# A change to a kernel

A Trainium2 kernel in raw Bass. Each change is traced through the code before it is run; then its result is given, and at the end why.

## The inputs

From the reference program:

~~~python
kernel_name = 'mk_vit_tower_cls_d1_tok_img768_r4_0b9cc5'
~~~

The reference program's inputs, by name, type and shape:

~~~text
x: float32 [16, 3, 96, 96]
cls_tok: float32 [1, 1, 192]
L0_tok_ln_gamma: float32 [3840]
L0_tok_ln_beta: float32 [3840]
L0_tok_W: float32 [192, 3840]
L0_tok_b: float32 [192]
L0_attn_wq: float32 [192, 192]
L0_attn_wk: float32 [192, 192]
L0_attn_wv: float32 [192, 192]
L0_attn_wo: float32 [192, 192]
L0_ffn_Wg: float32 [8, 192]
L0_ffn_bg: float32 [8]
L0_ffn_Wqkv: float32 [576, 192]
L0_ffn_bqkv: float32 [576]
L0_ffn_Wproj: float32 [192, 192]
L0_ffn_bproj: float32 [192]
L0_ffn_A: float32 [8, 16, 192]
L0_ffn_ba: float32 [8, 16]
L0_ffn_Bm: float32 [8, 576, 16]
L0_ffn_bb: float32 [8, 576]
~~~

## The kernel

This version passes the check below. Parts that the changes do not touch are left out, as marked.

~~~python
from contextlib import ExitStack
import concourse.bass as bass
from concourse import mybir
from concourse.alu_op_type import AluOpType as ALU
F32 = mybir.dt.float32
F32R = mybir.dt.float32r
BF16 = mybir.dt.bfloat16
U32 = mybir.dt.uint32
ACT = mybir.ActivationFunctionType
AX_X = mybir.AxisListType.X
P = 128
IMG = 16
CH = 3
GRID = 6
ROWS = 2 * GRID
WINS = GRID + 1
NPATCH = GRID * GRID
SEQ = NPATCH + 1
DIM = 192
HEADS = 12
HD = DIM // HEADS
EXP = 8
RANK = 16
TILES = IMG // 2
SLOT = 64
PDIM = 16 * 16 * 5 * CH
LN_EPS = 1e-5
LIN = DIM + EXP + 1
KB = DIM - P + EXP + 1
HCELLS = IMG // 2 * ROWS * WINS
HALF = IMG // 2 * NPATCH
PAIR = 4 * HD
SMAX_SCALE = HD ** -0.5
C_ID = 0
C_SELW = C_ID + P
C_SELB = C_SELW + P
C_STACK = C_SELB + P
C_COS = C_STACK + 64
C_SIN = C_COS + HD
C_TOK = C_SIN + HD
C_NTOK = C_TOK + 1
C_ONE = C_NTOK + 1
C_W0 = C_ONE + 1
C_W1 = C_W0 + 1
C_SELS = C_W1 + 1
C_IOTA = C_SELS + 2
C_HALF = C_IOTA + EXP
C_MEAN = C_HALF + TILES
C_MASK = C_MEAN + 1
C_N = C_MASK + 6 * SEQ
L_QKV1 = 0
L_O1 = L_QKV1 + 2 * 3 * DIM
L_QKV2 = L_O1 + 2 * DIM
L_AR = L_QKV2 + 3 * 3 * DIM
L_P2 = L_AR + 2 * (P + EXP)
L_BAR = L_P2 + 2 * DIM
L_BP = L_BAR + P + EXP
L_N = L_BP + DIM
def vit_tower(nc, x, tokw, tokgb, lnb, cls, lw, con, out):
    with ExitStack() as ctx:
        def sb(name, shape, dt=F32):
            return ctx.enter_context(nc.sbuf_tensor(name, shape, dt))
        def sem(name):
            return ctx.enter_context(nc.semaphore(name))
# ... lines 65 to 70 left out
        wg = sb("wg", [P, 2, 10, DIM])
        ws = sb("ws", [P, CH, 8, 3 * P], F32R)
        gb = sb("gb", [P, CH * 10, 2])
        brow = sb("brow", [1, DIM + P])
        clsT = sb("clsT", [P, 2])
        cn = sb("cn", [P, C_N])
        mk = sb("mk", [P, P + 6 * SEQ], BF16)
        lws = sb("lws", [P, L_N])
        eT = sb("eT", [P, 2, TILES, P])
        rows = sb("rows", [P, DIM])
        wmean = sb("wmean", [P, DIM])
        stT = sb("stT", [P, TILES, P])
        bmrep = sb("bmrep", [P, DIM])
# ... lines 84 to 92 left out
        hal = sb("hal", [P, P + EXP])
        rt = sb("rt", [P, 8, EXP])
        rti = sb("rti", [P, EXP], U32)
        hw = sb("hw", [P, P])
        rc = win[:, 0, 0:2].rearrange("p a (g d) -> p (a g) d", d=HD)
        rs = win[:, 0, 2:4].rearrange("p a (g d) -> p (a g) d", d=HD)
        qr = sb("qr", [P, 2, 24, 32])
        vs = sb("vs", [P, 2, HEADS, 32])
        qT = sb("qT", [P, 2, 3, P])
        kT = sb("kT", [P, 2, 3, P])
        pr = sb("pr", [P, 6, 2, SLOT])
        mx = sb("mx", [P, HEADS])
        pT = sb("pT", [P, 6, 2, SLOT])
        rec = sb("rec", [P, 2, HEADS])
        oT = sb("oT", [P, 2, P])
        pso = ctx.enter_context(nc.psum_tensor("pso", [P, 2, 512], F32))
        ppt = ctx.enter_context(nc.psum_tensor("ppt", [P, 2, 512], F32))
        bank = [pso[:, 0, :], pso[:, 1, :], ppt[:, 0, :], ppt[:, 1, :]]
        bank += [ctx.enter_context(nc.psum_tensor(f"bank{i}", [P, 512], F32)) for i in range(4, 8)]
        ident = cn[:, C_ID:C_ID + P]
        identb = mk[:, 0:P]
        maskb = mk[:, P:P + 6 * SEQ]
        d_x = [[sem(f"d_x{c}_first"), sem(f"d_x{c}_rest")] for c in range(CH)]
        d_w = [[sem(f"d_w{c}_outer"), sem(f"d_w{c}_centre")] for c in range(CH)]
        d_gb, d_cn, d_misc, d_lw, d_out = sem("d_gb"), sem("d_cn"), sem("d_misc"), sem("d_lw"), sem("d_out")
        v_fill = sem("v_fill")
        v_wg = sem("v_wg")
        v_xl = sem("v_xl")
# ... lines 121 to 127 left out
        v_mv = sem("v_mv")
        v_xn = sem("v_xn")
        v_rope = sem("v_rope")
        g_qr = sem("g_qr")
        g_bias = sem("g_bias")
        a_kt = sem("a_kt")
        a_qr = sem("a_qr")
        v_p = sem("v_p")
# ... lines 136 to 144 left out
        a_xt = sem("a_xt")
        a_v = sem("a_v")
# ... lines 147 to 152 left out
        g_fill = sem("g_fill")
# ... lines 154 to 169 left out
        p_o = sem("p_o")
        p_pr = sem("p_pr")
        p_ar = sem("p_ar")
        p_hw = sem("p_hw")
        block = ctx.enter_context(nc.Block())
        UNITS = 2 * TILES
        def cells_of(h):
            return slice(h * HCELLS, (h + 1) * HCELLS)
        def x_bank(u):
            return bank[7 if u < TILES else 4]
        @block.sync
        def _(sp):
            sp.dma_start(gb[:], tokgb).then_inc(d_gb, 16)
            for c in range(CH):
# ... lines 184 to 188 left out
                if c == 1:
                    sp.dma_start(cn[:], con).then_inc(d_cn, 16)
            sp.dma_start(brow[:], lnb).then_inc(d_misc, 16)
            sp.dma_start(clsT[:], cls).then_inc(d_misc, 16)
# ... lines 193 to 196 left out
            sp.wait_ge(d_out, 16 * TILES)
        @block.gpsimd
        def _(pool):
            nc.gpsimd.memset(qr[:], 0.0).then_inc(g_fill, 1)
            nc.gpsimd.memset(pr[:], 0.0).then_inc(g_fill, 1)
            nc.gpsimd.memset(pT[:], 0.0).then_inc(g_fill, 1)
            nc.gpsimd.memset(vs[:], 0.0).then_inc(g_fill, 1)
            nc.gpsimd.memset(xn[:], 1.0).then_inc(g_fill, 1)
            pool.wait_ge(d_cn, 16)
            nc.gpsimd.tensor_copy(mk[:, 0:P], cn[:, C_ID:C_ID + P])
            nc.gpsimd.tensor_copy(mk[:, P:P + 6 * SEQ], cn[:, C_MASK:C_N]).then_inc(g_fill, 1)
            for c in range(2):
                for h in range(2):
                    pool.wait_ge(d_x[c][h], 16)
            nc.gpsimd.tensor_tensor(xsum[:], xin[:, 0], xin[:, 1], ALU.add).then_inc(g_sum, 1)
            pool.wait_ge(a_sq, 2)
            nc.gpsimd.tensor_tensor(xsq[:, 1], xsq[:, 0], xsq[:, 1], ALU.add).then_inc(g_sum, 1)
            for h in range(2):
                pool.wait_ge(d_x[2][h], 16)
            pool.wait_ge(g_sum, 1)
            nc.gpsimd.tensor_tensor(xsum[:], xsum[:], xin[:, 2], ALU.add).then_inc(g_sum, 1)
            pool.wait_ge(a_sq, 3)
            pool.wait_ge(g_sum, 2)
            nc.gpsimd.tensor_tensor(xsq[:, 1], xsq[:, 1], xsq[:, 0], ALU.add).then_inc(g_sum, 1)
            pool.wait_ge(v_var, 1)
            nc.gpsimd.tensor_tensor(st[:, 3, :], st[:, 2, :], cn[:, C_HALF:C_HALF + TILES], ALU.pow).then_inc(g_rstd0, 1)
            def root(u):
                pool.wait_ge(v_mv, u + 1)
                if u >= 2:
                    pool.wait_ge(v_xn, u - 1)
                nc.gpsimd.tensor_tensor(mv[:, u % 2, 3:4], mv[:, u % 2, 2:3], cn[:, C_HALF:C_HALF + 1],
                                        ALU.pow).then_inc(g_rstd, 1)
            def rotate(u):
                h = HD // 2
                pool.wait_ge(v_rope, u + 1)
                if u >= 2:
                    pool.wait_ge(p_kt, u - 1)
                nc.gpsimd.tensor_tensor(qr[:, u % 2, :, 0:h], rc[:, :, 0:h], rs[:, :, h:HD], ALU.subtract)
                nc.gpsimd.tensor_tensor(qr[:, u % 2, :, h:HD], rc[:, :, h:HD], rs[:, :, 0:h], ALU.add).then_inc(g_qr, 1)
            def add_bias(u):
                pool.wait_ge(v_xn, u + 1)
                pool.wait_ge(d_lw, 16)
                nc.gpsimd.tensor_tensor(hid[:, u % TILES, :], hid[:, u % TILES, :], lws[:, L_BP:L_BP + DIM],
                                        ALU.add).then_inc(g_bias, 1)
            root(0)
            for u in range(UNITS):
# ... lines 243 to 249 left out
        def _(act):
            for h in range(2):
                act.dma_start(xin[:, 0, cells_of(h)], x[:, 0, cells_of(h)]).then_inc(d_x[0][h], 16)
            def x_high(c):
                for h in range(2):
                    cells = cells_of(h)
                    act.wait_ge(d_x[c][h], 16)
                    nc.scalar.activation(xh[:, c, cells], xin[:, c, cells], ACT.Copy).then_inc(a_xh, 1)
            def w_high(c, part):
                k = slice(4 * part, 4 * part + 4)
                act.wait_ge(v_wg, 2 * c + part + 1)
                nc.scalar.activation(ws[:, c, k, 0:P], wg[:, c % 2, k, 0:P], ACT.Copy)
                nc.scalar.activation(ws[:, c, k, 2 * P:2 * P + 64], wg[:, c % 2, k, P:DIM], ACT.Copy).then_inc(a_wh, 1)
            def square(c):
                if c == 2:
                    act.wait_ge(g_sum, 2)
                nc.scalar.activation(xsq[:, c % 2], xin[:, c], ACT.Square).then_inc(a_sq, 1)
# ... lines 267 to 277 left out
            for i in range(2):
                nc.scalar.activation(
                    stT[:, 4 * i:4 * i + 4, :].rearrange("p t (s q) -> p t s q", s=2)[:, :, :, 0:NPATCH],
                    bank[5 + i][:, 0:HALF].rearrange("p (t s q) -> p t s q", t=4, s=2), ACT.Copy).then_inc(a_stT, 1)
            def embed_evac(i):
                act.wait_ge(p_emb, i + 1)
                nc.scalar.activation(
                    eT[:, 0, 4 * i:4 * i + 4, :].rearrange("p t (s q) -> p t s q", s=2)[:, :, :, 0:NPATCH],
                    bank[2 * i][:, 0:HALF].rearrange("p (t s q) -> p t s q", t=4, s=2), ACT.Copy).then_inc(a_eT, 1)
            def xt_evac(u):
                act.wait_ge(p_xt, u + 1)
                if u >= 1:
                    act.wait_ge(p_v, u)
                b = x_bank(u)
                nc.scalar.activation(xT[0:64, 1, :], b[0:64, P:2 * P], ACT.Copy)
                nc.scalar.activation(xT[:, 0, :], b[:, 0:P], ACT.Copy).then_inc(a_xt, 1)
            def router_exp(u):
                act.wait_ge(v_lg, u - TILES + 1)
                nc.scalar.activation(rt[:, 2, :], rt[:, 1, :], ACT.Exp, accum_out=rt[:, 3, 0:1]).then_inc(a_re, 1)
            def hw_evac(u):
                act.wait_ge(p_hw, u - TILES + 1)
                nc.scalar.activation(xwT[0:KB, :], bank[5][0:KB, P:2 * P], ACT.Copy)
                nc.scalar.activation(hwT[:], bank[5][:, 0:P], ACT.Copy).then_inc(a_hw, 1)
            def qr_evac(u):
                act.wait_ge(p_qk, u + 1)
                act.wait_ge(p_kt, u - 1)
                nc.scalar.activation(qr[:, u % 2, :, 0:HD], bank[6][:, 0:2 * DIM].rearrange("p (g d) -> p g d", d=HD),
                                     ACT.Copy).then_inc(a_qr, 1)
            def v_evac(u):
                act.wait_ge(g_fill, 4)
                act.wait_ge(p_v, u + 1)
                if u >= 2:
                    act.wait_ge(p_o, u - 1)
                v = vs[:, u % 2].rearrange("p (n s) d -> p n (s d)", s=2)
                for s in range(2):
                    at = s * (32 + HD)
                    e = nc.scalar.activation(v[:, :, at:at + HD], bank[7][:, 0:DIM].rearrange(
                        "p (n s d) -> p n s d", s=2, d=HD)[:, :, s, :], ACT.Copy)
                e.then_inc(a_v, 1)
            def qkt_evac(u):
                act.wait_ge(p_qt, u + 1)
                if u >= 2:
                    act.wait_ge(p_s, u - 1)
                nc.scalar.activation(qT[:, u % 2].rearrange("p b t -> p (b t)"), bank[5][:, 0:3 * P],
                                     ACT.Copy).then_inc(a_qt, 1)
                act.wait_ge(p_kt, u + 1)
                nc.scalar.activation(kT[:, u % 2].rearrange("p b t -> p (b t)"), bank[6][:, 0:3 * P],
                                     ACT.Copy).then_inc(a_kt, 1)
            def exps(u):
                act.wait_ge(v_p, u + 1)
                nc.scalar.activation(pr[:, :, :, 0:SEQ], pr[:, :, :, 0:SEQ], ACT.Exp, scale=SMAX_SCALE).then_inc(a_e, 1)
            def pt_evac(u):
                act.wait_ge(g_fill, 3)
                act.wait_ge(p_pt, u + 1)
                if u >= 1:
                    act.wait_ge(p_o, u)
                nc.scalar.activation(pT[:].rearrange("p (y b) s q -> p y (b s) q", y=2)[:, :, :, 0:SEQ],
                                     ppt[:, :, 0:3 * P].rearrange("p y (g q) -> p y g q", q=SLOT)[:, :, :, 0:SEQ],
                                     ACT.Copy).then_inc(a_pt, 1)
            def o_evac(u):
                act.wait_ge(p_o, u + 1)
                if u >= 1:
                    act.wait_ge(p_pr, u)
                for k, n in ((0, P), (1, 64)):
                    e = nc.scalar.activation(oT[0:n, k, :].rearrange("p (i q) -> p i q", i=2),
                                             ppt[0:n, :, SLOT * k:SLOT * k + SLOT], ACT.Copy)
                e.then_inc(a_ot, 1)
            embed_evac(0)
# ... lines 346 to 368 left out
        def _(dve):
            made = [0]
            def mark(ins):
                ins.then_inc(v_self, 1)
                made[0] += 1
                return made[0]
            def after(n):
                dve.wait_ge(v_self, n)
# ... lines 377 to 397 left out
            def w_low(c, part):
                k = slice(4 * part, 4 * part + 4)
                dve.wait_ge(a_wh, 2 * c + part + 1)
                nc.vector.tensor_tensor(ws[:, c, k, P:2 * P], wg[:, c % 2, k, 0:P], ws[:, c, k, 0:P].bitcast(F32),
                                        ALU.subtract)
                nc.vector.tensor_tensor(ws[:, c, k, 2 * P + 64:3 * P], wg[:, c % 2, k, P:DIM],
                                        ws[:, c, k, 2 * P:2 * P + 64].bitcast(F32), ALU.subtract).then_inc(v_wl, 1)
            def x_low(c):
                dve.wait_ge(a_xh, 2 * c + 2)
                nc.vector.tensor_tensor(xl[:, c], xin[:, c], xh[:, c].bitcast(F32), ALU.subtract).then_inc(v_xl, 1)
            w_scale(0, 0)
            nc.vector.memset(eT[:, 0], 0.0).then_inc(v_fill, 1)
# ... lines 410 to 435 left out
            after(m)
            nc.vector.tensor_scalar(st[:, 2, :], st[:, 5, :], 0.0, LN_EPS, ALU.max, ALU.add).then_inc(v_var, 1)
            def embed_low(i):
                dve.wait_ge(p_emb, i + 1)
                nc.vector.tensor_copy(cl[:, 1, 4 * i:4 * i + 4, :, 0:NPATCH],
                                      bank[2 * i + 1][:, 0:HALF].rearrange("p (t s q) -> p t s q", t=4, s=2)).then_inc(v_eT, 1)
# ... lines 442 to 447 left out
            def token(u):
                dve.wait_ge(p_ht, u + 1)
                m = mark(nc.vector.scalar_tensor_tensor(hid[:, u, :], bank[5][:, 0:DIM], st[:, 6, u:u + 1],
                                                        bmrep[:], ALU.mult, ALU.add))
                after(m)
            def stats(u):
                if u >= TILES:
                    dve.wait_ge(v_h, u - TILES + 1)
                m = mark(nc.vector.bn_stats(bns[:, u % 2, :], hid[:, u % TILES, :]))
                after(m)
                m = mark(nc.vector.bn_aggr(mv[:, u % 2, 0:2], bns[:, u % 2, :]))
                after(m)
                nc.vector.tensor_scalar(mv[:, u % 2, 2:3], mv[:, u % 2, 1:2], LN_EPS, None, ALU.add).then_inc(v_mv, 1)
            def normalise(u):
                if u == 0:
                    dve.wait_ge(g_fill, 5)
                dve.wait_ge(g_rstd, u + 1)
                if u >= 2:
                    dve.wait_ge(p_xt, u - 1)
                if u >= TILES + 2:
                    dve.wait_ge(p_hw, u - TILES - 1)
                nc.vector.tensor_scalar(xn[:, u % 2, 0:DIM], hid[:, u % TILES, :], mv[:, u % 2, 0:1],
                                        mv[:, u % 2, 3:4], ALU.subtract, ALU.mult).then_inc(v_xn, 1)
            def rope(u):
                if u == 0:
                    dve.wait_ge(g_fill, 1)
                else:
                    dve.wait_ge(g_qr, u)
                dve.wait_ge(p_qk, u + 1)
                src = bank[6][:, 0:2 * DIM].rearrange("p (g d) -> p g d", d=HD)
                cos = cn[:, C_COS:C_COS + HD].unsqueeze(1).to_broadcast([P, 24, HD])
                sin = cn[:, C_SIN:C_SIN + HD].unsqueeze(1).to_broadcast([P, 24, HD])
                nc.vector.tensor_tensor(rc, src, cos, ALU.mult)
                nc.vector.tensor_tensor(rs, src, sin, ALU.mult).then_inc(v_rope, 1)
            def softmax_shift(u):
                dve.wait_ge(g_fill, 2)
                dve.wait_ge(p_s, u + 1)
                if u >= 1:
                    dve.wait_ge(p_pt, u)
                s = pso[:, :, 0:6 * SEQ].rearrange("p y (g k) -> p y g k", k=SEQ)
                m = mark(nc.vector.tensor_reduce(mx[:].rearrange("p (y g) -> p y g", y=2), s, AX_X, ALU.max))
                after(m)
                nc.vector.tensor_tensor(
                    pr[:].rearrange("p (y b) i k -> p y (b i) k", y=2)[:, :, :, 0:SEQ], s,
                    mx[:].rearrange("p (y g) -> p y g", y=2).unsqueeze(3).to_broadcast([P, 2, 6, SEQ]),
                    ALU.subtract).then_inc(v_p, 1)
            def divide(u):
                dve.wait_ge(a_e, u + 1)
                e = pr[:, :, :, 0:SEQ].rearrange("p g i k -> p (g i) k")
                m = mark(nc.vector.tensor_reduce(rec[:, 0, :], e, AX_X, ALU.add))
                after(m)
                m = mark(nc.vector.reciprocal(rec[:, 1, :], rec[:, 0, :]))
                after(m)
                nc.vector.tensor_tensor(e, e, rec[:, 1, :].unsqueeze(2).to_broadcast([P, HEADS, SEQ]),
                                        ALU.mult).then_inc(v_pn, 1)
            def residual(u):
                t = u % TILES
                dve.wait_ge(p_pr, u + 1)
                if u >= TILES:
                    dve.wait_ge(g_bias, u - TILES + 1)
                nc.vector.tensor_tensor(hid[:, t, :], hid[:, t, :], bank[4][:, 0:DIM],
                                        ALU.add).then_inc(v_h, 1)
            def router(u):
                n = u - TILES
# ... lines 512 to 519 left out
                after(m)
                nc.vector.tensor_scalar(rt[:, 1, :], lg, rt[:, 0, 0:1], None, ALU.subtract).then_inc(v_lg, 1)
                m = mark(nc.vector.max_index(rti[:], rt[:, 0, :], lg))
                after(m)
# ... lines 524 to 565 left out
        def _(pe):
            xhv = xh[:].rearrange("p c (i r m) -> p c i r m", r=ROWS, m=WINS)
            xlv = xl[:].rearrange("p c (i r m) -> p c i r m", r=ROWS, m=WINS)
            def cells(a):
                i0, i1 = (1, GRID) if a == 0 else (0, GRID - 1) if a == 3 else (0, GRID)
                r0 = 2 * i0 - 1 + a
                return i0, i1, slice(r0, r0 + 2 * (i1 - i0) - 1, 2)
            def moving(v, a, half, ih):
                return v[:, 8 * ih:8 * ih + 8, cells(a)[2], half:half + GRID]
            def patches(b, a):
                i0, i1, _ = cells(a)
                return b[:, 0:HALF].rearrange("p (n i j) -> p n i j", i=GRID, j=GRID)[:, :, i0:i1, :]
            pe.wait_ge(v_fill, 1)
            pe.wait_ge(d_gb, 16)
            def row_sums(c):
                pe.wait_ge(d_w[c][0], 16)
                pe.wait_ge(d_w[c][1], 16)
                for k in range(10):
                    n = 10 * c + k
                    g = n % 4
                    mm = pe.matmul(bank[4][32 * g:32 * g + 2, 0:DIM], gb[:, n, :], win[:, c, k, :],
                                   start=(n < 4), stop=(n >= CH * 10 - 4), tile_position=(0, 32 * g))
                return mm
            HIGH = ((0, xhv, 0),)
            X_LOW = ((0, xlv, 0),)
            W_LOW = ((2, xhv, 1), (2, xlv, 1), (1, xhv, 0))
            def windows(c, k, ih, passes):
                kind, a2, half = k // 4, (k // 2) % 2, k % 2
                a = 1 + a2 if kind == 1 else 3 * a2
                for part, v, b0 in passes:
                    opens = c == 0 and k == 0 and v is xhv and part != 1
                    closes = c == CH - 1 and k == 7 and (part == 1 or (part == 2 and v is xlv))
                    mm = pe.matmul(patches(bank[2 * ih + b0], a), ws[:, c, k, part * P:(part + 1) * P],
                                   moving(v[:, c], a, half, ih), start=opens, stop=closes, skip_group_check=True)
                return mm
            def wait_high(c, part):
                pe.wait_ge(a_xh, 2 * c + 2)
                pe.wait_ge(a_wh, 2 * c + part + 1)
            def wait_low(c, part):
                pe.wait_ge(v_xl, c + 1)
                pe.wait_ge(v_wl, 2 * c + part + 1)
# ... lines 607 to 620 left out
            for c in range(2):
# ... lines 622 to 629 left out
                mm = row_sums(c + 1)
            mm.then_inc(p_rows, 1)
            pe.wait_ge(v_fill, 2)
            pe.wait_ge(g_sum, 4)
            planes = [v.rearrange("p (i r m) -> p i r m", r=ROWS, m=WINS) for v in (xsum[:], xsq[:, 1])]
            for n, a in enumerate((1, 0, 3, 2)):
                for ih in range(2):
                    for g in range(4):
                        half = g % 2
                        w = C_ONE if a in (0, 3) else C_W0 + half
                        mm = pe.matmul(patches(bank[5 + ih][32 * g:32 * g + 1, :], a), cn[:, w:w + 1],
                                       moving(planes[g // 2], a, half, ih), start=(n == 0), stop=(n == 3),
                                       tile_position=(0, 32 * g))
            mm.then_inc(p_st, 1)
            def last_channel(ks, ih):
                for k in ks:
                    wait_high(2, k // 4)
                    wait_low(2, k // 4)
                    mm = windows(2, k, ih, HIGH + X_LOW + W_LOW)
                return mm
# ... lines 650 to 655 left out
            pe.matmul(bank[4][:, DIM:2 * DIM], brow[:, DIM:DIM + P], brow[:, 0:DIM],
                      start=False, stop=True).then_inc(p_rep, 1)
            last_channel(range(2, 3), 0)
            pe.wait_ge(a_stT, 2)
            for t in range(TILES):
                mm = pe.matmul(bank[6][:, 2 * t:2 * t + 2], stT[:, t, :], cn[:, C_SELS:C_SELS + 2], start=True, stop=True)
            mm.then_inc(p_sp, 1)
            last_channel(range(3, 8), 0).then_inc(p_emb, 1)
            def embed_token(u):
                pe.wait_ge(a_eT, 1 + u // 4)
                pe.wait_ge(v_eT, 1 + u // 4)
                if u >= 2:
                    pe.wait_ge(a_qt, u - 1)
                pe.transpose(bank[5][:, 0:P], eT[:, 0, u, :], ident)
                pe.matmul(bank[5][:, P:DIM], eT[:, 1, u, :], cn[:, C_STACK:C_STACK + 64], start=False, stop=False,
                          skip_group_check=True)
                pe.matmul(bank[5][:, 0:DIM], stT[:, u, :], wmean[:], start=False, stop=True,
                          skip_group_check=True).then_inc(p_ht, 1)
            def x_transpose(u):
                pe.wait_ge(v_xn, u + 1)
                if u >= TILES:
                    pe.wait_ge(v_h, u - 2)
                elif u >= 1:
                    pe.wait_ge(a_v, u)
                b = x_bank(u)
                pe.transpose(b[:, 0:P], xn[:, u % 2, 0:P], ident)
                pe.transpose(b[0:64, P:2 * P], xn[:, u % 2, P:DIM], ident).then_inc(p_xt, 1)
            def qk_rotary(u):
                w = lws[:, L_QKV1:L_O1].rearrange("p (k n) -> p k n", k=2)
                pe.wait_ge(a_xt, u + 1)
                if u >= 1:
                    pe.wait_ge(a_kt, u)
                else:
                    pe.wait_ge(v_var, 1)
                pe.matmul(bank[6][:, 0:2 * DIM], xT[:, 0, :], w[:, 0, 0:2 * DIM], start=True, stop=False)
                pe.matmul(bank[6][:, 0:2 * DIM], xT[0:64, 1, :], w[0:64, 1, 0:2 * DIM],
                          start=False, stop=True).then_inc(p_qk, 1)
            def values(u):
                w = lws[:, L_QKV1:L_O1].rearrange("p (k n) -> p k n", k=2)
                if u >= 1:
                    pe.wait_ge(a_v, u)
                pe.matmul(bank[7][:, 0:DIM], xT[:, 0, :], w[:, 0, 2 * DIM:3 * DIM], start=True, stop=False)
                pe.matmul(bank[7][:, 0:DIM], xT[0:64, 1, :], w[0:64, 1, 2 * DIM:3 * DIM],
                          start=False, stop=True).then_inc(p_v, 1)
            def low_rank(u):
                pe.wait_ge(a_xt, u + 1)
                w = lws[:, L_AR:L_P2].rearrange("p (k n) -> p k n", k=2)
                pe.matmul(bank[4][:, 0:P + EXP], xT[:, 0, :], w[:, 0], start=True, stop=False)
                pe.matmul(bank[4][:, 0:P + EXP], xT[0:64, 1, :], w[0:64, 1], start=False, stop=True).then_inc(p_ar, 1)
            def qk_direct(u):
                pe.wait_ge(a_kt, u)
                pe.matmul(bank[6][:, 0:2 * DIM], xT[:, 0, :], lws[:, L_QKV2:L_QKV2 + 2 * DIM], start=True, stop=False)
            def v_direct(u):
                pe.wait_ge(a_v, u)
                pe.matmul(bank[7][:, 0:DIM], xT[:, 0, :], lws[:, L_QKV2 + 2 * DIM:L_QKV2 + 3 * DIM],
                          start=True, stop=False)
            def qk_biased(u):
                pe.wait_ge(a_hw, u - TILES + 1)
                pe.matmul(bank[6][:, 0:2 * DIM], xwT[0:KB, :], lws[0:KB, L_QKV2 + 3 * DIM:L_QKV2 + 5 * DIM],
                          start=False, stop=False)
            def qkv_experts(u):
                w = lws[:, L_QKV2:L_AR].rearrange("p (k n) -> p k n", k=3)
                pe.matmul(bank[6][:, 0:2 * DIM], hwT[:], w[:, 2, 0:2 * DIM], start=False, stop=True).then_inc(p_qk, 1)
                pe.matmul(bank[7][:, 0:DIM], xwT[0:KB, :], w[0:KB, 1, 2 * DIM:3 * DIM], start=False, stop=False)
                pe.matmul(bank[7][:, 0:DIM], hwT[:], w[:, 2, 2 * DIM:3 * DIM], start=False, stop=True).then_inc(p_v, 1)
            def hw_transpose(u):
                pe.wait_ge(v_hw, u - TILES + 1)
                pe.wait_ge(a_qt, u)
                pe.transpose(bank[5][:, 0:P], hw[:], ident)
                pe.transpose(bank[5][0:KB, P:2 * P], xn[:, u % 2, P:LIN], ident).then_inc(p_hw, 1)
            def qk_transpose(u):
                if u < TILES:
                    pe.wait_ge(g_qr, u + 1)
                else:
                    pe.wait_ge(a_qr, u - TILES + 1)
                q = qr[:, u % 2].rearrange("p (k b g) d -> p k b (g d)", k=2, b=3)
                if u + 1 < TILES:
                    pe.wait_ge(v_xn, u + 2)
                for b in range(3):
                    mm = pe.transpose(bank[5][:, b * P:(b + 1) * P], q[:, 0, b, :], ident)
                mm.then_inc(p_qt, 1)
                for b in range(3):
                    mm = pe.transpose(bank[6][:, b * P:(b + 1) * P], q[:, 1, b, :], ident)
                mm.then_inc(p_kt, 1)
            def scores(u):
                pe.wait_ge(a_qt, u + 1)
                pe.wait_ge(a_kt, u + 1)
                if u >= 1:
                    pe.wait_ge(v_p, u)
                else:
                    pe.wait_ge(a_eT, 1)
                    pe.wait_ge(v_eT, 1)
                masked = u < TILES
                if masked:
                    pe.wait_ge(g_fill, 6)
                    for y in range(2):
                        pe.matmul(bank[y][:, 0:6 * SEQ], identb, maskb, start=True, stop=True,
                                  skip_group_check=True)
                for b in range(3):
                    for i in range(2):
                        for r in range(4):
                            y, s = r // 2, r % 2
                            col = (2 * b + i) * SEQ
                            mm = pe.matmul(bank[y][SLOT * s:SLOT * s + SLOT, col:col + SEQ],
                                           qT[32 * r:32 * r + 32, u % 2, b, SLOT * i:SLOT * i + SLOT],
                                           kT[32 * r:32 * r + 32, u % 2, b, SLOT * i:SLOT * i + SEQ],
                                           start=not masked, stop=True,
                                           tile_position=(32 * r, SLOT * s), skip_group_check=True)
                mm.then_inc(p_s, 1)
            def p_transpose(u):
                pe.wait_ge(v_pn, u + 1)
                if u >= 1:
                    pe.wait_ge(a_ot, u)
                else:
                    pe.wait_ge(a_eT, 2)
                    pe.wait_ge(v_eT, 2)
                for g in range(6):
                    mm = pe.transpose(bank[2 + g // 3][:, (g % 3) * P:(g % 3) * P + P],
                                      pr[:, g].rearrange("p i k -> p (i k)"), ident)
                mm.then_inc(p_pt, 1)
            def attend(u):
                pe.wait_ge(a_pt, u + 1)
                pe.wait_ge(a_v, u + 1)
                for g in range(6):
                    y, b = g // 3, g % 3
                    c, k = g % 4, g // 4
                    for s in range(2):
                        for i in range(2):
                            mm = pe.matmul(bank[2 + i][32 * c:32 * c + 32, SLOT * k:SLOT * k + SLOT],
                                           vs[SLOT * i:SLOT * i + SLOT, u % 2, 4 * b + 2 * y + s, :],
                                           pT[SLOT * i:SLOT * i + SLOT, g, s, :],
                                           start=(s == 0), stop=(s == 1), tile_position=(SLOT * i, 32 * c))
                mm.then_inc(p_o, 1)
            def project(u):
                pe.wait_ge(a_ot, u + 1)
                if u >= 1:
                    pe.wait_ge(v_h, u)
                if TILES <= u + 2 < UNITS:
                    pe.wait_ge(v_lg, u + 3 - TILES)
                at = L_O1 if u < TILES else L_P2
                for k, n in ((0, P), (1, 64)):
                    mm = pe.matmul(bank[4][:, 0:DIM], oT[0:n, k, :], lws[0:n, at + k * DIM:at + (k + 1) * DIM],
                                   start=(k == 0), stop=(k == 1))
                mm.then_inc(p_pr, 1)
            last_channel(range(0, 1), 1)
            embed_token(0)
# ... lines 802 to 806 left out
            for u in range(UNITS + 2):
# ... lines 808 to 824 left out
                    embed_token(u + 1)
                if layer1:
                    qk_rotary(u)
                if layer2:
                    qk_direct(u)
                    hw_transpose(u)
                    v_direct(u)
                if b >= 0:
                    attend(b)
                if layer1:
                    values(u)
                if u == 0:
                    last_channel(range(5, 6), 1)
                if layer2:
                    qk_biased(u)
                if b >= 0:
                    project(b)
                if layer2:
                    qkv_experts(u)
def shape_constants():
    import numpy as np
    c = np.zeros((P, C_N), np.float32)
    tok = np.arange(P) % SLOT
    real = (tok < NPATCH).astype(np.float32)
    c[:, C_ID:C_ID + P] = np.eye(P)
# ... lines 850 to 854 left out
    c[:, C_STACK:C_STACK + 64] = np.tile(np.eye(64), (2, 1))
    pos = np.where(tok < NPATCH, tok + 1, 0).astype(np.float32)
    freq = np.float32(10000.0) ** (-np.arange(0, HD, 2, dtype=np.float32) / HD)
    ang = (pos[:, None] * freq[None, :]).astype(np.float32)
    c[:, C_COS:C_COS + HD] = np.tile(np.cos(ang), (1, 2))
    c[:, C_SIN:C_SIN + HD] = np.tile(np.sin(ang), (1, 2))
    c[:, C_TOK], c[:, C_NTOK], c[:, C_ONE] = real, 1 - real, 1
    right = np.arange(P) >= 64
    c[:, C_W0], c[:, C_W1] = 1 + right, 2 - right
    c[:, C_IOTA:C_IOTA + EXP] = np.arange(EXP)
    c[:, C_HALF:C_HALF + TILES] = -0.5
    place = np.r_[np.arange(1, SEQ), 0]
    hidden = np.where(place[None, :] > place[:, None], np.float32(-1e30), np.float32(0))
    for s in range(2):
        c[SLOT * s:SLOT * s + SEQ, C_MASK:C_N] = np.tile(hidden, (1, 6))
    return c
def kernel(**inputs):
    import numpy as np
    import concourse.bacc as bacc
    from concourse.bass_utils import run_bass_kernel_spmd
    a = {k: np.asarray(v) for k, v in inputs.items()}
    x = a["x"].reshape(IMG, CH, ROWS, 8, GRID, 2, 8)
    xp = np.zeros((2, 8, 8, CH, IMG, ROWS, WINS), np.float32)
    xp[1, :, :, :, :, :, 0:GRID] = x[:, :, :, :, :, 0].transpose(3, 5, 1, 0, 2, 4)
    xp[0, :, :, :, :, :, 1:WINS] = x[:, :, :, :, :, 1].transpose(3, 5, 1, 0, 2, 4)
    xp = xp.reshape(P, CH, IMG * ROWS * WINS)
    def tok_tiles(w):
        w = w.reshape(-1, 2, 8, 16, 5, CH)
        t = np.zeros((2, 8, 8, CH, 10, w.shape[0]), np.float32)
        copy = {(0, 0): 1, (1, 1): 2, (0, 1): 3, (1, 0): 4}
        for k in range(8):
            kind, a2, half = k // 4, (k // 2) % 2, k % 2
            row = 1 + a2 if kind == 1 else 3 * a2
            s = w[:, row % 2, :, :, copy[(row // 2, half)], :].reshape(-1, 8, 2, 8, CH)
            t[:, :, :, :, k] = s.transpose(2, 1, 3, 4, 0)
        for a2 in range(2):
            s = w[:, a2, :, :, 0, :].reshape(-1, 8, 2, 8, CH).transpose(2, 1, 3, 4, 0)
            t[1, :, :, :, 8 + a2], t[0, :, :, :, 8 + a2] = s[0], s[1]
        return t.reshape(P, CH, 10, -1)
    tokw = tok_tiles(a["L0_tok_W"])
    tokgb = tok_tiles(np.stack([a["L0_tok_ln_gamma"], a["L0_tok_ln_beta"]])).reshape(P, CH * 10, 2)
    cls = np.zeros((P, 2), np.float32)
    cls[:, 0] = a["cls_tok"].reshape(DIM)[:P]
    cls[:DIM - P, 1] = a["cls_tok"].reshape(DIM)[P:]
    lnb = np.zeros((1, DIM + P), np.float32)
    lnb[0, :DIM] = a["L0_tok_b"]
    lnb[0, DIM:] = np.arange(P) % SLOT < NPATCH
    lw = np.zeros((P, L_N), np.float32)
    def put(at, w):
        n = w.shape[1]
        lw[:, at:at + n] = w[:P]
        lw[:w.shape[0] - P, at + n:at + 2 * n] = w[P:]
    halves = np.r_[np.arange(0, HD, 2), np.arange(1, HD, 2)]
    wq, wk = (a[f"L0_attn_{n}"].reshape(HEADS, HD, DIM)[:, halves].reshape(DIM, DIM) for n in ("wq", "wk"))
    put(L_QKV1, np.concatenate([wq, wk, a["L0_attn_wv"]]).T)
    wqkv = np.concatenate([a["L0_ffn_Wqkv"].T, a["L0_ffn_bb"], a["L0_ffn_bqkv"][None]])
    put(L_QKV2, wqkv)
    lw[:, L_QKV2 + 6 * DIM:L_AR] = a["L0_ffn_Bm"].transpose(0, 2, 1).reshape(EXP * RANK, 3 * DIM)
    put(L_AR, np.concatenate([a["L0_ffn_A"].reshape(EXP * RANK, DIM), a["L0_ffn_Wg"]]).T)
    for at, w in ((L_O1, a["L0_attn_wo"]), (L_P2, a["L0_ffn_Wproj"])):
        put(at, w.T.reshape(3, 2, 2, HD, DIM).transpose(1, 0, 2, 3, 4).reshape(DIM, DIM))
    lw[:, L_BAR:L_BAR + P] = a["L0_ffn_ba"].reshape(1, -1)
    lw[:, L_BAR + P:L_BP] = a["L0_ffn_bg"][None]
    lw[:, L_BP:L_N] = a["L0_ffn_bproj"][None]
    arrays = {"in_x": xp, "in_tokw": tokw, "in_tokgb": tokgb, "in_b": lnb, "in_cls": cls,
              "in_lw": lw, "in_con": shape_constants()}
    arrays = {k: np.ascontiguousarray(v) for k, v in arrays.items()}
    nc = bacc.Bacc("TRN2", target_bir_lowering=False, num_devices=1)
    args = [nc.dram_tensor(k, v.shape, mybir.dt.from_np(v.dtype), kind="ExternalInput").ap() for k, v in arrays.items()]
    out = nc.dram_tensor("out", (TILES, P, DIM), F32, kind="ExternalOutput").ap()
    vit_tower(nc, *args, out)
    got = run_bass_kernel_spmd(nc, [arrays], core_ids=[0]).results[0]["out"]
    got = got.reshape(IMG, SLOT, DIM)
    return np.concatenate([got[:, NPATCH:SEQ], got[:, 0:NPATCH]], axis=1)
~~~

## The check

Each version is built for the chip and then run in the instruction-level simulator with its race detector on. The run must end, and the outputs must be finite and agree with the reference within bounds. A version can fail by a data race, a semaphore race, a deadlock, NaN or inf, wrong values, a read of memory that it has not written, or a refusal by the build. The simulator fills memory that was never written with NaN and refuses most reads of bytes that still belong to an earlier tile.

## Change 1, to the kernel above

~~~diff
--- before.py
+++ after.py
@@ -47,7 +47,7 @@
 C_HALF = C_IOTA + EXP
 C_MEAN = C_HALF + TILES
 C_MASK = C_MEAN + 1
-C_N = C_MASK + 6 * SEQ
+C_N = C_MASK + 4 * SEQ
 L_QKV1 = 0
 L_O1 = L_QKV1 + 2 * 3 * DIM
 L_QKV2 = L_O1 + 2 * DIM
@@ -74,7 +74,7 @@
         brow = sb("brow", [1, DIM + P])
         clsT = sb("clsT", [P, 2])
         cn = sb("cn", [P, C_N])
-        mk = sb("mk", [P, P + 6 * SEQ], BF16)
+        mk = sb("mk", [P, P + 4 * SEQ], BF16)
         lws = sb("lws", [P, L_N])
         eT = sb("eT", [P, 2, TILES, P])
         rows = sb("rows", [P, DIM])
@@ -96,22 +96,23 @@
         hw = sb("hw", [P, P])
         rc = win[:, 0, 0:2].rearrange("p a (g d) -> p (a g) d", d=HD)
         rs = win[:, 0, 2:4].rearrange("p a (g d) -> p (a g) d", d=HD)
-        qr = sb("qr", [P, 2, 24, 32])
+        qr = sb("qr", [P, 2, 3 * DIM + 2 * HD])
         vs = sb("vs", [P, 2, HEADS, 32])
-        qT = sb("qT", [P, 2, 3, P])
-        kT = sb("kT", [P, 2, 3, P])
+        qT = sb("qT", [96, 2, 2, P])
+        kT = sb("kT", [96, 2, 4, P])
         pr = sb("pr", [P, 6, 2, SLOT])
         mx = sb("mx", [P, HEADS])
         pT = sb("pT", [P, 6, 2, SLOT])
         rec = sb("rec", [P, 2, HEADS])
         oT = sb("oT", [P, 2, P])
-        pso = ctx.enter_context(nc.psum_tensor("pso", [P, 2, 512], F32))
+        pso = ctx.enter_context(nc.psum_tensor("pso", [P, 3, 512], F32))
         ppt = ctx.enter_context(nc.psum_tensor("ppt", [P, 2, 512], F32))
         bank = [pso[:, 0, :], pso[:, 1, :], ppt[:, 0, :], ppt[:, 1, :]]
-        bank += [ctx.enter_context(nc.psum_tensor(f"bank{i}", [P, 512], F32)) for i in range(4, 8)]
+        bank += [ctx.enter_context(nc.psum_tensor(f"bank{i}", [P, 512], F32)) for i in range(4, 7)]
+        bank += [pso[:, 2, :]]
         ident = cn[:, C_ID:C_ID + P]
         identb = mk[:, 0:P]
-        maskb = mk[:, P:P + 6 * SEQ]
+        maskb = mk[:, P:P + 4 * SEQ]
         d_x = [[sem(f"d_x{c}_first"), sem(f"d_x{c}_rest")] for c in range(CH)]
         d_w = [[sem(f"d_w{c}_outer"), sem(f"d_w{c}_centre")] for c in range(CH)]
         d_gb, d_cn, d_misc, d_lw, d_out = sem("d_gb"), sem("d_cn"), sem("d_misc"), sem("d_lw"), sem("d_out")
@@ -173,6 +174,13 @@
         p_hw = sem("p_hw")
         block = ctx.enter_context(nc.Block())
         UNITS = 2 * TILES
+        def q_slots(u):
+            return qr[:, u % 2, 0:DIM].rearrange("p (h d) -> p h d", d=HD)
+        def k_slots(u):
+            k = qr[:, u % 2, DIM:DIM + 2 * (DIM + HD)].rearrange("p (e c) -> p e c", e=2)
+            return k[:, :, 0:DIM].rearrange("p e (n c) -> p e n c", c=32)[:, :, :, 0:HD]
+        def by_parity(k):
+            return k.rearrange("p (n e) d -> p e n d", e=2)
         def cells_of(h):
             return slice(h * HCELLS, (h + 1) * HCELLS)
         def x_bank(u):
@@ -204,7 +212,7 @@
             nc.gpsimd.memset(xn[:], 1.0).then_inc(g_fill, 1)
             pool.wait_ge(d_cn, 16)
             nc.gpsimd.tensor_copy(mk[:, 0:P], cn[:, C_ID:C_ID + P])
-            nc.gpsimd.tensor_copy(mk[:, P:P + 6 * SEQ], cn[:, C_MASK:C_N]).then_inc(g_fill, 1)
+            nc.gpsimd.tensor_copy(mk[:, P:P + 4 * SEQ], cn[:, C_MASK:C_N]).then_inc(g_fill, 1)
             for c in range(2):
                 for h in range(2):
                     pool.wait_ge(d_x[c][h], 16)
@@ -231,8 +239,12 @@
                 pool.wait_ge(v_rope, u + 1)
                 if u >= 2:
                     pool.wait_ge(p_kt, u - 1)
-                nc.gpsimd.tensor_tensor(qr[:, u % 2, :, 0:h], rc[:, :, 0:h], rs[:, :, h:HD], ALU.subtract)
-                nc.gpsimd.tensor_tensor(qr[:, u % 2, :, h:HD], rc[:, :, h:HD], rs[:, :, 0:h], ALU.add).then_inc(g_qr, 1)
+                for lo, hi, op in ((0, h, ALU.subtract), (h, HD, ALU.add)):
+                    c, s = rc[:, :, lo:hi], rs[:, :, h - lo:2 * h - lo]
+                    nc.gpsimd.tensor_tensor(q_slots(u)[:, :, lo:hi], c[:, 0:HEADS], s[:, 0:HEADS], op)
+                    last = nc.gpsimd.tensor_tensor(k_slots(u)[:, :, :, lo:hi], by_parity(c[:, HEADS:2 * HEADS]),
+                                                   by_parity(s[:, HEADS:2 * HEADS]), op)
+                last.then_inc(g_qr, 1)
             def add_bias(u):
                 pool.wait_ge(v_xn, u + 1)
                 pool.wait_ge(d_lw, 16)
@@ -301,27 +313,27 @@
             def qr_evac(u):
                 act.wait_ge(p_qk, u + 1)
                 act.wait_ge(p_kt, u - 1)
-                nc.scalar.activation(qr[:, u % 2, :, 0:HD], bank[6][:, 0:2 * DIM].rearrange("p (g d) -> p g d", d=HD),
+                nc.scalar.activation(q_slots(u), bank[6][:, 0:DIM].rearrange("p (h d) -> p h d", d=HD), ACT.Copy)
+                nc.scalar.activation(k_slots(u), by_parity(bank[6][:, DIM:2 * DIM].rearrange("p (h d) -> p h d", d=HD)),
                                      ACT.Copy).then_inc(a_qr, 1)
             def v_evac(u):
                 act.wait_ge(g_fill, 4)
                 act.wait_ge(p_v, u + 1)
                 if u >= 2:
                     act.wait_ge(p_o, u - 1)
-                v = vs[:, u % 2].rearrange("p (n s) d -> p n (s d)", s=2)
                 for s in range(2):
-                    at = s * (32 + HD)
-                    e = nc.scalar.activation(v[:, :, at:at + HD], bank[7][:, 0:DIM].rearrange(
-                        "p (n s d) -> p n s d", s=2, d=HD)[:, :, s, :], ACT.Copy)
+                    h = slice(6 * s, 6 * s + 6)
+                    e = nc.scalar.activation(vs[:, u % 2, h, s * HD:s * HD + HD],
+                                             bank[7][:, 0:DIM].rearrange("p (h d) -> p h d", d=HD)[:, h], ACT.Copy)
                 e.then_inc(a_v, 1)
             def qkt_evac(u):
                 act.wait_ge(p_qt, u + 1)
                 if u >= 2:
                     act.wait_ge(p_s, u - 1)
-                nc.scalar.activation(qT[:, u % 2].rearrange("p b t -> p (b t)"), bank[5][:, 0:3 * P],
+                nc.scalar.activation(qT[:, u % 2].rearrange("p b t -> p (b t)"), bank[5][0:96, 0:2 * P],
                                      ACT.Copy).then_inc(a_qt, 1)
                 act.wait_ge(p_kt, u + 1)
-                nc.scalar.activation(kT[:, u % 2].rearrange("p b t -> p (b t)"), bank[6][:, 0:3 * P],
+                nc.scalar.activation(kT[:, u % 2].rearrange("p b t -> p (b t)"), bank[6][0:96, 0:4 * P],
                                      ACT.Copy).then_inc(a_kt, 1)
             def exps(u):
                 act.wait_ge(v_p, u + 1)
@@ -484,12 +496,12 @@
                 dve.wait_ge(p_s, u + 1)
                 if u >= 1:
                     dve.wait_ge(p_pt, u)
-                s = pso[:, :, 0:6 * SEQ].rearrange("p y (g k) -> p y g k", k=SEQ)
-                m = mark(nc.vector.tensor_reduce(mx[:].rearrange("p (y g) -> p y g", y=2), s, AX_X, ALU.max))
+                s = pso[:, :, 0:4 * SEQ].rearrange("p r (g k) -> p r g k", k=SEQ)
+                m = mark(nc.vector.tensor_reduce(mx[:].rearrange("p (r g) -> p r g", r=3), s, AX_X, ALU.max))
                 after(m)
                 nc.vector.tensor_tensor(
-                    pr[:].rearrange("p (y b) i k -> p y (b i) k", y=2)[:, :, :, 0:SEQ], s,
-                    mx[:].rearrange("p (y g) -> p y g", y=2).unsqueeze(3).to_broadcast([P, 2, 6, SEQ]),
+                    pr[:].rearrange("p (r e) i k -> p r (e i) k", e=2)[:, :, :, 0:SEQ], s,
+                    mx[:].rearrange("p (r g) -> p r g", r=3).unsqueeze(3).to_broadcast([P, 3, 4, SEQ]),
                     ALU.subtract).then_inc(v_p, 1)
             def divide(u):
                 dve.wait_ge(a_e, u + 1)
@@ -693,7 +705,7 @@
             def values(u):
                 w = lws[:, L_QKV1:L_O1].rearrange("p (k n) -> p k n", k=2)
                 if u >= 1:
-                    pe.wait_ge(a_v, u)
+                    pe.wait_ge(v_p, u)
                 pe.matmul(bank[7][:, 0:DIM], xT[:, 0, :], w[:, 0, 2 * DIM:3 * DIM], start=True, stop=False)
                 pe.matmul(bank[7][:, 0:DIM], xT[0:64, 1, :], w[0:64, 1, 2 * DIM:3 * DIM],
                           start=False, stop=True).then_inc(p_v, 1)
@@ -706,7 +718,7 @@
                 pe.wait_ge(a_kt, u)
                 pe.matmul(bank[6][:, 0:2 * DIM], xT[:, 0, :], lws[:, L_QKV2:L_QKV2 + 2 * DIM], start=True, stop=False)
             def v_direct(u):
-                pe.wait_ge(a_v, u)
+                pe.wait_ge(v_p, u)
                 pe.matmul(bank[7][:, 0:DIM], xT[:, 0, :], lws[:, L_QKV2 + 2 * DIM:L_QKV2 + 3 * DIM],
                           start=True, stop=False)
             def qk_biased(u):
@@ -728,18 +740,19 @@
                     pe.wait_ge(g_qr, u + 1)
                 else:
                     pe.wait_ge(a_qr, u - TILES + 1)
-                q = qr[:, u % 2].rearrange("p (k b g) d -> p k b (g d)", k=2, b=3)
-                if u + 1 < TILES:
-                    pe.wait_ge(v_xn, u + 2)
-                for b in range(3):
-                    mm = pe.transpose(bank[5][:, b * P:(b + 1) * P], q[:, 0, b, :], ident)
+                for b in range(2):
+                    mm = pe.transpose(bank[5][0:96, b * P:(b + 1) * P], qr[:, u % 2, 96 * b:96 * b + 96], ident)
                 mm.then_inc(p_qt, 1)
-                for b in range(3):
-                    mm = pe.transpose(bank[6][:, b * P:(b + 1) * P], q[:, 1, b, :], ident)
+                for b in range(4):
+                    at = DIM + 96 * b
+                    mm = pe.transpose(bank[6][0:96, b * P:(b + 1) * P], qr[:, u % 2, at:at + 96], ident)
                 mm.then_inc(p_kt, 1)
             def scores(u):
                 pe.wait_ge(a_qt, u + 1)
                 pe.wait_ge(a_kt, u + 1)
+                pe.wait_ge(a_v, u + 1)
+                if u + 1 < TILES:
+                    pe.wait_ge(a_xt, u + 2)
                 if u >= 1:
                     pe.wait_ge(v_p, u)
                 else:
@@ -748,19 +761,17 @@
                 masked = u < TILES
                 if masked:
                     pe.wait_ge(g_fill, 6)
-                    for y in range(2):
-                        pe.matmul(bank[y][:, 0:6 * SEQ], identb, maskb, start=True, stop=True,
+                    for r in range(3):
+                        pe.matmul(pso[:, r, 0:4 * SEQ], identb, maskb, start=True, stop=True,
                                   skip_group_check=True)
-                for b in range(3):
-                    for i in range(2):
-                        for r in range(4):
-                            y, s = r // 2, r % 2
-                            col = (2 * b + i) * SEQ
-                            mm = pe.matmul(bank[y][SLOT * s:SLOT * s + SLOT, col:col + SEQ],
-                                           qT[32 * r:32 * r + 32, u % 2, b, SLOT * i:SLOT * i + SLOT],
-                                           kT[32 * r:32 * r + 32, u % 2, b, SLOT * i:SLOT * i + SEQ],
-                                           start=not masked, stop=True,
-                                           tile_position=(32 * r, SLOT * s), skip_group_check=True)
+                for n in range(12):
+                    r, i, s = n % 3, n // 2 % 2, n % 2
+                    to = pso[SLOT * s:SLOT * s + SLOT, r, 0:4 * SEQ].rearrange("p (e i k) -> p e i k", e=2, i=2)
+                    mm = pe.matmul(to[:, :, i],
+                                   qT[32 * r:32 * r + 32, u % 2, s, SLOT * i:SLOT * i + SLOT],
+                                   kT[32 * r:32 * r + 32, u % 2, s:4:2, SLOT * i:SLOT * i + SEQ],
+                                   start=not masked, stop=True,
+                                   tile_position=(32 * r, SLOT * s), skip_group_check=True)
                 mm.then_inc(p_s, 1)
             def p_transpose(u):
                 pe.wait_ge(v_pn, u + 1)
@@ -777,12 +788,11 @@
                 pe.wait_ge(a_pt, u + 1)
                 pe.wait_ge(a_v, u + 1)
                 for g in range(6):
-                    y, b = g // 3, g % 3
                     c, k = g % 4, g // 4
                     for s in range(2):
                         for i in range(2):
                             mm = pe.matmul(bank[2 + i][32 * c:32 * c + 32, SLOT * k:SLOT * k + SLOT],
-                                           vs[SLOT * i:SLOT * i + SLOT, u % 2, 4 * b + 2 * y + s, :],
+                                           vs[SLOT * i:SLOT * i + SLOT, u % 2, 6 * s + g, :],
                                            pT[SLOT * i:SLOT * i + SLOT, g, s, :],
                                            start=(s == 0), stop=(s == 1), tile_position=(SLOT * i, 32 * c))
                 mm.then_inc(p_o, 1)
@@ -828,7 +838,6 @@
                 if layer2:
                     qk_direct(u)
                     hw_transpose(u)
-                    v_direct(u)
                 if b >= 0:
                     attend(b)
                 if layer1:
@@ -836,6 +845,7 @@
                 if u == 0:
                     last_channel(range(5, 6), 1)
                 if layer2:
+                    v_direct(u)
                     qk_biased(u)
                 if b >= 0:
                     project(b)
@@ -866,7 +876,7 @@
     place = np.r_[np.arange(1, SEQ), 0]
     hidden = np.where(place[None, :] > place[:, None], np.float32(-1e30), np.float32(0))
     for s in range(2):
-        c[SLOT * s:SLOT * s + SEQ, C_MASK:C_N] = np.tile(hidden, (1, 6))
+        c[SLOT * s:SLOT * s + SEQ, C_MASK:C_N] = np.tile(hidden, (1, 4))
     return c
 def kernel(**inputs):
     import numpy as np
@@ -912,7 +922,7 @@
     lw[:, L_QKV2 + 6 * DIM:L_AR] = a["L0_ffn_Bm"].transpose(0, 2, 1).reshape(EXP * RANK, 3 * DIM)
     put(L_AR, np.concatenate([a["L0_ffn_A"].reshape(EXP * RANK, DIM), a["L0_ffn_Wg"]]).T)
     for at, w in ((L_O1, a["L0_attn_wo"]), (L_P2, a["L0_ffn_Wproj"])):
-        put(at, w.T.reshape(3, 2, 2, HD, DIM).transpose(1, 0, 2, 3, 4).reshape(DIM, DIM))
+        put(at, w.T.reshape(2, 6, HD, DIM).transpose(1, 0, 2, 3).reshape(DIM, DIM))
     lw[:, L_BAR:L_BAR + P] = a["L0_ffn_ba"].reshape(1, -1)
     lw[:, L_BAR + P:L_BP] = a["L0_ffn_bg"][None]
     lw[:, L_BP:L_N] = a["L0_ffn_bproj"][None]
~~~

### Trace

1. The diff in order.
- `C_N` and `mk` drop from six mask copies to four (222 to 148 columns).
- `qr` becomes [P,2,608], `qT` [96,2,2,P] and `kT` [96,2,4,P].
- `pso` grows to three banks, and `bank[7]` becomes `pso[:, 2, :]`.
- `q_slots`, `k_slots` and `by_parity` are new.
- `rotate` and `qr_evac` write through them. `v_evac` places heads 0-5 low and 6-11 high.
- `qkt_evac` copies 96 partitions.
- `softmax_shift` reads three banks of four groups.
- `values` and `v_direct` wait on `v_p` instead of `a_v`. `v_direct` moves after `attend`.
- `qk_transpose` loses its `v_xn` wait and makes 2+4 transposes.
- `scores` gains `a_v` and `a_xt` waits and has 12 matmuls.
- `attend` reads head `6*s+g`. The projection weights are reordered and the host mask is tiled by 4.

2. PSUM space: 3 (`pso`) + 2 (`ppt`) + 3 (`bank4`..`bank6`) = 8 banks, exactly the eight that exist. SBUF: `mk`, `cn`, `qr`, `qT` and `kT` all shrink or hold; `qT` goes from 768 to 512 floats, `kT` goes from 768 to 1024, `qr` from 1536 to 1216. No growth in total.

3. Layout of `qr`. K starts at column 192 with two rows of 208. Even heads sit at 192+32n, and odd heads at 192+208+32n = 400+32n. Is a block of 96 aligned with them? Blocks start at 192, 288, 384 and 480. In block 2 the odd heads 1,3,5 start at 400, 432 and 464, so at offsets 16, 48 and 80. Block 3 holds 496, 528 and 560, the last ending at 576 = the block end. Gaps are columns never written after `memset(qr[:], 0.0)`, so they are zero. The slice `k[:, :, 0:DIM]` ends at 208+192 = 400 of 416, in range. The layout holds.

4. Dot products. Q block s holds heads 6s..6s+5; rows 32r..32r+31 carry heads 6s+2r and 6s+2r+1. K block s has head 6s+2r in the first 16 rows and zeros below; block s+2 has head 6s+2r+1 in the last 16. `s:4:2` gives {0,2} or {1,3}, so e selects the head. Each score is one head only.

5. The 12 trips: n=0 gives (r,i,s)=(0,0,0), n=1 (1,0,1), n=5 (2,0,1), n=7 (1,1,1), n=11 (2,1,1). r=n%3 pairs with (i,s) from n%4, so all 12 combinations occur once. Output columns are (2e+i)*37 up to 148, matching `0:4 * SEQ`; output and moving operand are both [64,2,37]. Can two row tiles meet in one bank, which the Trainium skill's PSUM page calls a collision? Bank r takes row tile r alone, after the full-array mask matmul; the old code also followed full-array masks with small tiles. Masked trips use `start=False` over bits set by the mask matmul on columns 0:148. Unmasked trips clear bits but not data, and no trip adds to another's columns.

6. Softmax and output. `pso` view is [P,3,4,37]; `mx` 3x4 = 12; `pr` as r, (e i) has strides 256 and 64, mergeable, so g=2r+e. `attend` takes `6 * s + g` = 6s+2r+e, the same head. Result rows are 32g+16s+d, since `v_evac` puts half s at column `s * HD`, the other half staying zero. Weight order `reshape(2,6,HD,DIM).transpose(1,0,2,3)` is g,s,d. They agree, and 64 rows for k=1 are g=4,5. In `attend` bank 2+i still takes row tile 64i alone.

7. `rotate`: for lo=0, s reads 8:16 with subtract; for lo=8, 0:8 with add, as before. K operands are [P,2,6,8], three free dims, the same rank as `softmax_shift`'s passing tensor_tensor. All operands are in SBUF, legal for GpSimd. ACT's `k_slots` copy has three free dims as `pt_evac` does. The second ACT copy carries `a_qr`; ACT is strict FIFO by the Trainium skill. Transposes write [96,128] into `bank[6]` columns 0:512, exactly 2 KiB.

8. Bank 7 is now both scores and x/v bank. Middle trip, u=3. `x_transpose(4)` waits `a_v` 4; `values(3)` before it waited `v_p` 3, so softmax of 2 has read bank 7. `scores(3)` waits `a_v` 4 and `a_xt` 5, so v(3) and x(4) are evacuated. `values(4)` waits `v_p` 4, softmax of 3 done. First trip: `values(0)` follows `qk_rotary(0)`, which waits `a_xt` 1. At u=7, `u + 1 < TILES` fails, and `x_bank(8)` is `bank[4]`, so no wait is owed. `v_direct(8)` waits `v_p` 8. Last, u=15: `scores(15)` waits `a_v` 16 and `v_p` 15. DVE reading bank 7 never overlaps ACT or PE there.

9. Do moved waits deadlock? `v_direct(u)` precedes `qkv_experts(u)` still, and `scores(u-1)` must sit in the left-out loop lines earlier in the trip, since no printed later line calls it. `v_evac(u)` needs `p_o` u-1, from `attend(u-2)` of trip u, before `scores(u)`. `scores(u)` needs `x_transpose(u+1)` ahead of it on PE, and ACT must run `xt_evac(u+1)` and `v_evac(u)` before `exps(u)`. The loop lines and ACT's order are left out. On DVE, the old `v_xn` wait already forced `normalise(u+1)` ahead of `softmax_shift(u)`, which supports that order.

10. The dropped wait `v_xn` u+2 in `qk_transpose(u)` had held bank 5 until `token(u+1)` had read it. Printed order: `embed_token(u+1)`, then `qk_rotary(u)`, then in the next trip `qk_transpose(u)`. What now closes it? If `x_transpose(u+1)` runs first in that trip, its own `pe.wait_ge(v_xn, u + 1)`, for its argument u+1, is v_xn u+2, the same value. Alternatively `g_qr` u+1 needs `rope(u)`, which waits `p_qk` later than `p_ht`; `token(u+1)` ahead of `rope(u)` on the in-order DVE would also close it. Both deciding orders are in left-out lines, so this stays a residual risk and not a finding.

11. Weighing: shapes, head mapping, zero gaps, mask, bank budget and the bank 7 handshake all close on printed lines. The riskiest new access is `scores` writing `pso[:, 2]`, closed by `pe.wait_ge(a_v, u + 1)` with `pe.wait_ge(a_xt, u + 2)`, and on the next writer by `pe.wait_ge(v_p, u)`. What remains is the removed bank 5 wait (a race) and the unseen issue orders (a deadlock). The forecast is a pass.

Verdict before the run: it passes the check (chance of passing: 77 in 100).

### Result

The version passed the check.

## Why change 1 passed

A near version failed with a data race:

~~~text
PsumBankConflict: PSUM bank conflict (core 0): PE WRITE(pso) and the earlier PE WRITE(pso) both use PSUM bank 0, partitions 0-31, and nothing orders them: the earlier instruction is PE instruction #336 and engine PE is only synchronized with PE instructions through #328. PSUM collision: two Tensor Engine matmuls from different row tiles (stationary operands at SBUF partitions 0 and 32, tiling mode 32x64) write the same PSUM bank quadrant (partitions 0-63 and 0-63) without ordering. The PE array runs different row tiles of one tiling mode concurrently; on trn2 this is NRT error 1004 (PSUM_COLLISION) at 4 or more fp32 columns per matmul and silently wrong sums at 1-2 columns.
[cut]
~~~

From that version to this one (the hunks that bear on the fault; 7 others are left out):

~~~diff
--- before.py
+++ after.py
@@ -106,11 +106,12 @@
         rec = sb("rec", [P, 2, HEADS])
         oT = sb("oT", [P, 2, P])
-        pso = ctx.enter_context(nc.psum_tensor("pso", [P, 2, 512], F32))
+        pso = ctx.enter_context(nc.psum_tensor("pso", [P, 3, 512], F32))
         ppt = ctx.enter_context(nc.psum_tensor("ppt", [P, 2, 512], F32))
         bank = [pso[:, 0, :], pso[:, 1, :], ppt[:, 0, :], ppt[:, 1, :]]
-        bank += [ctx.enter_context(nc.psum_tensor(f"bank{i}", [P, 512], F32)) for i in range(4, 8)]
+        bank += [ctx.enter_context(nc.psum_tensor(f"bank{i}", [P, 512], F32)) for i in range(4, 7)]
+        bank += [pso[:, 2, :]]
         ident = cn[:, C_ID:C_ID + P]
         identb = mk[:, 0:P]
-        maskb = mk[:, P:P + 6 * SEQ]
+        maskb = mk[:, P:P + 4 * SEQ]
         d_x = [[sem(f"d_x{c}_first"), sem(f"d_x{c}_rest")] for c in range(CH)]
         d_w = [[sem(f"d_w{c}_outer"), sem(f"d_w{c}_centre")] for c in range(CH)]
@@ -705,5 +706,5 @@
                 w = lws[:, L_QKV1:L_O1].rearrange("p (k n) -> p k n", k=2)
                 if u >= 1:
-                    pe.wait_ge(a_v, u)
+                    pe.wait_ge(v_p, u)
                 pe.matmul(bank[7][:, 0:DIM], xT[:, 0, :], w[:, 0, 2 * DIM:3 * DIM], start=True, stop=False)
                 pe.matmul(bank[7][:, 0:DIM], xT[0:64, 1, :], w[0:64, 1, 2 * DIM:3 * DIM],
@@ -718,5 +719,5 @@
                 pe.matmul(bank[6][:, 0:2 * DIM], xT[:, 0, :], lws[:, L_QKV2:L_QKV2 + 2 * DIM], start=True, stop=False)
             def v_direct(u):
-                pe.wait_ge(a_v, u)
+                pe.wait_ge(v_p, u)
                 pe.matmul(bank[7][:, 0:DIM], xT[:, 0, :], lws[:, L_QKV2 + 2 * DIM:L_QKV2 + 3 * DIM],
                           start=True, stop=False)
@@ -750,4 +751,7 @@
                 pe.wait_ge(a_qt, u + 1)
                 pe.wait_ge(a_kt, u + 1)
+                pe.wait_ge(a_v, u + 1)
+                if u + 1 < TILES:
+                    pe.wait_ge(a_xt, u + 2)
                 if u >= 1:
                     pe.wait_ge(v_p, u)
@@ -758,10 +762,11 @@
                 if masked:
                     pe.wait_ge(g_fill, 6)
-                    for y in range(2):
-                        pe.matmul(bank[y][:, 0:6 * SEQ], identb, maskb, start=True, stop=True,
+                    for r in range(3):
+                        pe.matmul(pso[:, r, 0:4 * SEQ], identb, maskb, start=True, stop=True,
                                   skip_group_check=True)
                 for n in range(12):
                     r, i, s = n % 3, n // 2 % 2, n % 2
-                    mm = pe.matmul(bank[i][SLOT * s:SLOT * s + SLOT, 2 * r * SEQ:2 * (r + 1) * SEQ],
+                    to = pso[SLOT * s:SLOT * s + SLOT, r, 0:4 * SEQ].rearrange("p (e i k) -> p e i k", e=2, i=2)
+                    mm = pe.matmul(to[:, :, i],
                                    qT[32 * r:32 * r + 32, u % 2, s, SLOT * i:SLOT * i + SLOT],
                                    kT[32 * r:32 * r + 32, u % 2, s:4:2, SLOT * i:SLOT * i + SEQ],
~~~

Six head pairs come from three row tiles (`qT[32 * r:32 * r + 32, ...]`), and `pso` must receive them all. The rule is in the message and on the Trainium skill's PSUM page: matmuls from different row tiles of one tiling mode must not write one bank and quadrant unordered.

The near version wrote `bank[i][SLOT * s:SLOT * s + SLOT, ...]`, so bank and half depended on i and s, not on r. With i=0, s=0 the trips are n=0, 4 and 8, with r=0, 1 and 2: three row tiles in bank 0, partitions 0-63. The message names row tiles 0 and 32; that pair is likely n=0 and n=4.

Here `to = pso[SLOT * s:SLOT * s + SLOT, r, 0:4 * SEQ]` gives row tile r its own bank r. The kernel before the change was protected by `y, s = r // 2, r % 2`: two row tiles per bank, in different partition halves.

The third bank is `bank += [pso[:, 2, :]]`, shared with x and v. In `scores`, `pe.wait_ge(a_v, u + 1)` and `pe.wait_ge(a_xt, u + 2)` let ACT finish reading it first. `pe.wait_ge(v_p, u)` in `values` and `v_direct` keeps the next v out until the previous softmax has read it. The pass is the simulator's; no chip run is shown.

The trace in hindsight. The forecast was right. Step 5 decided it ("Bank r takes row tile r alone"), with step 8 for the shared bank.

Step 2 is false in "`cn`, `qr`, `qT` and `kT` all shrink or hold": `kT` grows from 768 to 1024 floats per partition. The total still falls.

Step 5 is false in "output and moving operand are both [64,2,37]": the moving slice of `kT` is [32,2,37]; the output alone has 64 partitions.

Steps 9 and 10 rested on left-out loop lines, including where `qk_transpose` is called. The run settles both doubts for the simulator: no deadlock, and no race over bank 5 after the `v_xn` wait was removed.

To carry over. When small matmuls are regrouped over row tiles, list row tile, bank and partition half for every trip, and check that no bank quadrant receives two row tiles of one tiling mode without ordering. If that takes another bank, check the waits of its previous readers and next writers.
